# A change to a kernel

A Trainium2 kernel in Tile. Each change is traced through the code before it is run; then its result is given, and at the end why.

## The inputs

From the reference program:

~~~python
kernel_name = 'mk_gnn_ffn_d1_gnn_r8_7ced3d'
~~~

The reference program's inputs, by name, type and shape:

~~~text
x: float32 [12500, 256]
src: int32 [200000]
dst: int32 [200000]
L0_gnn_W1: float32 [256, 256]
L0_gnn_b1: float32 [256]
L0_gnn_W2: float32 [256, 256]
L0_gnn_b2: float32 [256]
L0_gnn_W3: float32 [256, 256]
L0_gnn_b3: float32 [256]
L0_ffn_attention_mask: float32 [8, 1, 1, 512]
L0_ffn_wr: float32 [256, 1]
L0_ffn_br: float32 [1]
L0_ffn_w1: float32 [256, 1024]
L0_ffn_b1: float32 [1024]
L0_ffn_w2: float32 [1024, 256]
L0_ffn_b2: float32 [256]
~~~

## The kernel

This version passes the check below. Parts that the changes do not touch are left out, as marked.

~~~python
import math
from contextlib import ExitStack
import concourse.bass as bass
import concourse.tile as tile
from concourse import mybir
from concourse._compat import with_exitstack
from concourse.bass import ds
F32 = mybir.dt.float32
BF16 = mybir.dt.bfloat16
I32 = mybir.dt.int32
AF = mybir.ActivationFunctionType
OP = mybir.AluOpType
AX = mybir.AxisListType
DVE = mybir.EngineType.DVE
P = 128
N = 12500
D = 256
E = 200000
H = 4 * D
NB = (N + P - 1) // P
TAIL = N - (NB - 1) * P
GT = 4
GE = GT * P
NT = (E + P - 1) // P
NG = (NT + GT - 1) // GT
TC = (NT + P - 1) // P
UG = (E + NB * (GE - 1)) // GE
UT = UG * GT
# ... lines 29 to 33 left out
GP = 8
GQ = (NG + GP - 1) // GP
GC = P // GP
# ... lines 37 to 39 left out
SC = 32
# ... lines 41 to 44 left out
HOT = NP * WB
PASSES = (3, NP, 2)
BUILT = (3, 1, 0)
# ... lines 48 to 50 left out
U = P // 2
CHUNKS = (128, 128, 24, 10, 6, 4) + 10 * (2,)
PAIRED = 5
# ... lines 54 to 65 left out
R = 16
KEPT = 88
YB = 9
PARTS = 3
# ... lines 70 to 89 left out
):
# ... lines 91 to 93 left out
    const = ctx.enter_context(tc.tile_pool(name="const", bufs=1))
    small = ctx.enter_context(tc.tile_pool(name="small", bufs=2))
    dram = ctx.enter_context(tc.tile_pool(name="dram", bufs=1, space=bass.MemoryType.DRAM))
    slots = dram.tile([P * UT, 2], I32, name="slots")
    counts = [dram.tile([NS, P, 2 * WB, HB * U], BF16, name=f"counts{p}") for p in range(NP)]
# ... lines 99 to 103 left out
    iota = const.tile([P, P], F32, name="iota")
    nc.gpsimd.iota(iota, pattern=[[1, P]], base=0, channel_multiplier=0, allow_small_or_imprecise_dtypes=True)
    iota_h = const.tile([P, P], BF16, name="iota_h")
    nc.vector.tensor_copy(iota_h, iota)
    iota_g = const.tile([P, P, GT], BF16, name="iota_g")
    nc.vector.tensor_copy(iota_g, iota[:, :, None].to_broadcast([P, P, GT]))
    col_less = const.tile([P, P], F32, name="col_less")
    nc.gpsimd.iota(col_less, pattern=[[1, P]], base=0, channel_multiplier=-1, allow_small_or_imprecise_dtypes=True)
    pcol = const.tile([P, 1], F32, name="pcol")
    nc.gpsimd.iota(pcol, pattern=[[0, 1]], base=0, channel_multiplier=1, allow_small_or_imprecise_dtypes=True)
    ident = const.tile([P, P], F32, name="ident")
    nc.vector.tensor_scalar(ident, col_less, 0.0, None, op0=OP.is_equal)
    before = const.tile([P, P], F32, name="before")
    nc.vector.tensor_scalar(before, col_less, 0.0, None, op0=OP.is_gt)
    ones = const.tile([P, P], F32, name="ones")
    nc.vector.memset(ones, 1.0)
    eps = const.tile([P, 1], F32, name="eps")
    nc.vector.memset(eps, EPS)
    mean = const.tile([P, NB], F32, name="mean")
    rstd = const.tile([P, NB], F32, name="rstd")
    weight = const.tile([P, NB], F32, name="weight")
    dis = const.tile([P, NB], F32, name="dis")
    of_graph = ExitStack()
    graph = of_graph.enter_context(tc.tile_pool(name="graph", bufs=1))
    idx = graph.tile([P, UT], I32, name="idx")
    lo = graph.tile([P, UT], BF16, name="lo")
    here = graph.tile([P, UG], F32, name="here")
    there = graph.tile([P, UG], F32, name="there")
    block_at = graph.tile([1, UG], I32, name="block_at")
    ring_at = graph.tile([1, NG], I32, name="ring_at")
    cnt = graph.tile([P, NB], F32, name="cnt")
    unruly = graph.tile([1, 1], I32, name="unruly")
    bad = const.tile([P, 9], F32, name="bad")
    nc.vector.memset(bad, 0.0)
    begin = graph.tile([P, HOT], I32, name="begin")
# ... lines 139 to 150 stand in the diff
    nc.vector.tensor_scalar(odd_i, prow, 1, None, op0=OP.bitwise_and)
    odd = graph.tile([P, 1], F32, name="odd")
    nc.vector.tensor_copy(odd, odd_i)
    odd_at = graph.tile([P, 1], F32, name="odd_at")
    nc.vector.tensor_scalar(odd_at, odd, float(NB), None, op0=OP.mult)
    own_half = graph.tile([P, P], F32, name="own_half")
    nc.vector.tensor_scalar(own_half, iota, float(U), None, op0=OP.is_ge)
    nc.vector.tensor_scalar(own_half, own_half, odd, None, op0=OP.is_equal)
    pair = graph.tile([P, U], F32, name="pair")
    half_row = graph.tile([P, 1], F32, name="half_row")
    nc.vector.tensor_tensor(half_row, pcol, odd, OP.subtract)
    nc.vector.tensor_scalar(half_row, half_row, 0.5, None, op0=OP.mult)
    nc.vector.tensor_scalar(pair, iota[:, :U], half_row, None, op0=OP.is_equal)
    layer_w = ((gw1, gb1), (gw2, gb2), (gw3, gb3))
    def layer_product(pool, i):
        wt = pool.tile([P, DC, D], F32, name="gw", bufs=1)
        nc.scalar.dma_start(wt, layer_w[i][0].rearrange("(c p) f -> p c f", p=P))
        return wt
    def on_all(pool, v, n, name):
        t = pool.tile([P, n], F32, name=name, bufs=1)
        nc.scalar.dma_start(t, rows(v, n))
        return t
    def groups():
        b = 0
        while b < NB:
            n = min(GB, NB - b)
            if b + n == NB and TAIL < P and n > 1:
                n -= 1
            yield b, n
            b += n
# ... lines 181 to 216 left out
    def in_lanes(steps):
        lanes = []
        steps = iter(steps)
        while True:
            lanes = [lane for lane in lanes if next(lane, "end") != "end"]
            lane = next(steps, None)
            if lane is not None:
                next(lane)
                lanes.append(lane)
            elif not lanes:
                break
    of_first = ExitStack()
    first_pool = of_first.enter_context(tc.tile_pool(name="first", bufs=2))
    x_all = first_pool.tile([P, NB + 1, D], F32, name="x_all", bufs=1)
    CC = (GQ + GC - 1) // GC
    first_of = first_pool.tile([P, CC], I32, name="first_of", bufs=1)
    nc.vector.memset(first_of, 0)
    with nc.allow_non_contiguous_dma(reason="one target of each group"):
# ... lines 235 to 245 left out
    dt = first_pool.tile([P, TC * P], F32, name="dt", bufs=1)
    sf = first_pool.tile([P, TC, P], F32, name="sf", bufs=1)
    high = first_pool.tile([P, GT, GQ * GP], BF16, name="high", bufs=1)
    digit = first_pool.tile([P, GT, GQ * GP], BF16, name="digit", bufs=1)
    nc.gpsimd.memset(high, -1.0)
# ... lines 251 to 258 left out
    nc.vector.tensor_scalar(own_group, iota[:, :GP], p_f[:, 0:1], None, op0=OP.is_equal)
    own_digit = first_pool.tile([P, 16], F32, name="own_digit", bufs=1)
    nc.vector.tensor_scalar(own_digit, iota[:, :16], p_f[:, 1:2], None, op0=OP.is_equal)
# ... lines 262 to 264 left out
    with ExitStack() as s:
        edges = s.enter_context(tc.tile_pool(name="tiles", bufs=1))
        psum = s.enter_context(tc.tile_pool(name="ps_tiles", bufs=2, space=bass.MemoryType.PSUM))
        nc.gpsimd.memset(lo, -1.0)
        of = []
        full = TC * P if E == TC * P * P else (TC - 1) * P
        for k, (v, fill) in enumerate(((dst, -1), (src, 0))):
            raw = edges.tile([P, TC, P], I32, name=f"raw{k}")
            if full < NT:
                nc.gpsimd.memset(raw[:, TC - 1, :], fill)
            nc.sync.dma_start(raw[:, : full // P, :], v[: full * P].rearrange("(c t e) -> t c e", t=P, e=P))
            more = E // P - full
            if more:
                nc.sync.dma_start(
                    raw[:more, TC - 1, :], v[full * P : (full + more) * P].rearrange("(t e) -> t e", e=P)
                )
            if ER:
                nc.sync.dma_start(
                    raw[more : more + 1, TC - 1, :ER], v[E - ER : E].rearrange("(t e) -> t e", t=1)
                )
            rawf = edges.tile([P, TC, P], F32, name=f"rawf{k}") if k == 0 else sf
            (nc.vector if k == 0 else nc.gpsimd).tensor_copy(rawf, raw)
            of.append(rawf)
        load_x(x_all)
        for c in range(0, TC, 4):
            n = min(4, TC - c)
# ... lines 291 to 296 left out
        di = edges.tile([P, TC * P], I32, name="di")
# ... lines 298 to 300 left out
        hi_i = edges.tile([P, NG * GT], I32, name="hi_i")
        nc.vector.memset(hi_i[:, NT:], -1)
        nc.vector.tensor_scalar(hi_i[:, :NT], li, 3, None, op0=OP.logical_shift_right)
        by_place = lambda t: t.rearrange("p (g j) -> p j g", j=GT)
        nc.vector.tensor_copy(high[:, :, :NG], by_place(hi_i))
        lo_i = edges.tile([P, NG * GT], I32, name="lo_i")
# ... lines 307 to 309 left out
        if ER:
            no = edges.tile([P, 1], F32, name="no")
            nc.vector.tensor_scalar(no, dt[:, NT - 1 : NT], 0.0, float(2 * P), op0=OP.min, op1=OP.mult)
            at = (NT - 1) % GT
            nc.vector.tensor_tensor(
                high[:, at, NG - 1 : NG], high[:, at, NG - 1 : NG], no, OP.add
# ... lines 316 to 326 left out
    for first in range(0, FROM_DVE, 26):
        end = min(first + 26, FROM_DVE)
        of_x.append((first, end, *first_stats(first_pool, x_all, first, end), OP.add))
    def last_stats():
# ... lines 331 to 337 left out
        of_x.append((FROM_DVE, NB, mv[:, :, 0], sd, OP.subtract))
    sq = graph.tile([P, NB], F32, name="sq")
# ... lines 340 to 342 left out
    with ExitStack() as s:
        hot = s.enter_context(tc.tile_pool(name="hot0", bufs=2))
        edges = s.enter_context(tc.tile_pool(name="count", bufs=1))
# ... lines 346 to 348 left out
        nc.vector.tensor_copy(iota_q, iota[:, :16, None].to_broadcast([P, 16, GP]))
# ... lines 350 to 352 left out
        for q0, q1 in ((0, half), (half, GQ)):
            n = q1 - q0
            for j in range(GT):
                of_q = lambda t: t[:, j, q0 * GP : q1 * GP].rearrange("p (q g) -> p q g", g=GP)[:, :, None, :]
                t_h = hot.tile([P, GQ - half, 16, GP], BF16, name="t_h")
                nc.vector.tensor_tensor(
                    t_h[:, :n], of_q(high).to_broadcast([P, n, 16, GP]),
                    iota_q[:, None, :, :].to_broadcast([P, n, 16, GP]), OP.is_equal,
                )
                t_d = hot.tile([P, GQ - half, GP, GP], BF16, name="t_d")
                nc.vector.tensor_tensor(
                    t_d[:, :n], of_q(digit).to_broadcast([P, n, GP, GP]),
                    iota_q[:, None, :GP, :].to_broadcast([P, n, GP, GP]), OP.is_equal,
                )
                for k in range(n):
                    q = q0 + k
                    nc.tensor.matmul(
# ... lines 370 to 372 left out
                        stop=(j == GT - 1 and (q % per_bank == per_bank - 1 or q == GQ - 1)),
# ... lines 374 to 376 left out
        per = edges.tile([P, CC, P], F32, name="per")
# ... lines 378 to 380 left out
        for c in range(CC):
            k0, n = c * GC, min(GC, GQ - c * GC)
            own = hot.tile([P, GC * GP, GP], F32, name="own_c", bufs=1)
            nc.vector.tensor_tensor(
                own[:, : n * GP, :], flat[:, k0 : k0 + n].rearrange("p k d g -> p (k d) g"),
                own_group[:, None, :].to_broadcast([P, n * GP, GP]), OP.mult,
            )
            of_c = hot.tile([P, GC, GP], F32, name="of_c")
            nc.vector.tensor_reduce(
                of_c[:, :n].rearrange("p k d -> p (k d)"), own[:, : n * GP, :], AX.X, OP.add
            )
            wide = hot.tile([P, GC, 16, GP], F32, name="wide")
            nc.vector.tensor_tensor(
                wide[:, :n], of_c[:, :n, None, :].to_broadcast([P, n, 16, GP]),
                own_digit[:, None, :, None].to_broadcast([P, n, 16, GP]), OP.mult,
# ... lines 396 to 401 left out
            nc.vector.tensor_copy(per[:, c, :], p_per[:, c, :])
        low = edges.tile([P, CC], I32, name="low")
        nc.vector.tensor_scalar(low, first_of, P - 1, None, op0=OP.bitwise_and)
        lowf = edges.tile([P, CC], F32, name="lowf")
        nc.vector.tensor_copy(lowf, low)
# ... lines 407 to 412 left out
        for g in range(CC):
            for k, op in ((0, OP.is_ge), (1, OP.is_lt)):
                at = edges.tile([P, NB], F32, name=f"at_b{g}{k}")
                nc.vector.tensor_scalar(at, iota[:, :NB], blkf[:, k, g : g + 1], None, op0=OP.is_equal)
                part = edges.tile([P, P], F32, name=f"part{g}{k}")
                nc.vector.tensor_scalar(part, iota, lowf[:, g : g + 1], None, op0=op)
                parts[g, k] = at, part
        pdeg = pairs_of.rearrange("p m k d g -> p (m k d g)")[:, :NB]
        for g in range(CC):
            for k in range(2):
                at, part = parts[g, k]
                nc.vector.tensor_tensor(part, part, per[:, g, :], OP.mult)
                nc.tensor.matmul(pdeg, part, at, start=(g == 0 and k == 0), stop=(g == CC - 1 and k == 1))
# ... lines 426 to 428 left out
    def group_starts(work, psum):
        p0 = psum.tile([P, NG], F32, name="p0")
        nc.tensor.matmul(p0, ones[0:1, :], dt[0:1, 0 : NG * GT : GT], start=True, stop=True)
# ... lines 432 to 436 left out
        nc.vector.tensor_scalar(block_at[:, :NG], b0, float(NB - 1), float(D), op0=OP.min, op1=OP.mult)
        slot_b = work.tile([1, NG], I32, name="slot_b")
        nc.vector.tensor_scalar(slot_b, b0, R - 1, None, op0=OP.bitwise_and)
        nc.vector.tensor_scalar(ring_at, slot_b, float(D), None, op0=OP.mult)
# ... lines 441 to 446 left out
        nc.vector.tensor_scalar(there[:, :NG], rf, pcol, None, op0=OP.is_gt)
        yield
        for c in range(0, TC, 4):
            n = min(4, TC - c)
# ... lines 451 to 458 left out
        far = work.tile([P, NG, GT], F32, name="far")
        nc.vector.tensor_tensor(
            far, dt[:, : NG * GT].rearrange("p (g t) -> p g t", t=GT),
            p0[:, :, None].to_broadcast([P, NG, GT]), OP.subtract,
# ... lines 463 to 465 left out
        nc.vector.scalar_tensor_tensor(farf, farf, -float(P - 1), farf, op0=OP.add, op1=OP.mult)
        if NT < NG * GT:
# ... lines 468 to 471 left out
        nc.vector.tensor_reduce(bad[:, 0:1], farf, AX.X, OP.max)
# ... lines 473 to 476 left out
        for e in sorted(set(ends)):
            if groups_done(e) < NG:
                nc.vector.memset(least[:, groups_done(e) : groups_done(e) + 1], float(e * P))
        nc.vector.tensor_tensor(least, p0[0:1, :], least, OP.is_lt)
        nc.vector.tensor_reduce(bad[0:1, 8:9], least, AX.X, OP.max)
        yield
        for k, h in enumerate(sorted(set(PASSES))):
            t = first_group(h * WB) * GT
            nc.vector.tensor_scalar(bad[:, 2 + k : 3 + k], dt[:, t - 1 : t], float(h * WB * P), None, op0=OP.is_ge)
        yield
    def sort_edges():
        with ExitStack() as s:
            edges = s.enter_context(tc.tile_pool(name="edges", bufs=1))
            hot = s.enter_context(tc.tile_pool(name="hot", bufs=2))
            work = s.enter_context(tc.tile_pool(name="work", bufs=2))
            slot = edges.tile([P, UT, 2], I32, name="slot")
# ... lines 493 to 514 left out
            if ER:
                sent = edges.tile([P, 1], F32, name="sent")
                nc.vector.tensor_scalar(sent, pcol, float(ER), float(2 * NB), op0=OP.is_ge, op1=OP.mult)
# ... lines 518 to 521 left out
            def one_hot(of, c, n, width, name):
                t = hot.tile([P, HC if name != "rank" else RC, width], BF16, name=f"oh_{name}")
                nc.vector.tensor_tensor(
                    t[:, :n, :],
                    of[:, c : c + n, None].to_broadcast([P, n, width]),
                    iota_h[:, None, :width].to_broadcast([P, n, width]),
                    OP.is_equal,
# ... lines 529 to 531 left out
            with tc.tile_pool(name="ps_deg", bufs=1, space=bass.MemoryType.PSUM) as psum:
# ... lines 533 to 543 left out
                nc.vector.tensor_scalar(n_i[:NB], pn[:NB], float(GE - 1), None, op0=OP.add)
# ... lines 545 to 550 left out
                nc.vector.tensor_scalar(base, pb, float(GE), None, op0=OP.mult)
# ... lines 552 to 556 left out
                nc.gpsimd.iota(past, pattern=[[1, UG]], base=0, channel_multiplier=0, allow_small_or_imprecise_dtypes=True)
# ... lines 558 to 560 left out
                nc.vector.tensor_scalar(block_at, pu, float(NB - 1), float(D), op0=OP.min, op1=OP.mult)
            nc.vector.memset(here, 1.0)
            nc.vector.memset(there, 0.0)
            psum = s.enter_context(tc.tile_pool(name="ps_sort", bufs=2, space=bass.MemoryType.PSUM))
            def rank(c, n, base, pos):
                oh = one_hot(hi, c, n, NB, "rank")
                pr = psum.tile([P, RC + 1, NB], F32, name="pr")
                nc.tensor.matmul(
                    pr[:, : n + 1, :], ones[0:1, :], base[:, None, :].to_broadcast([1, n + 1, NB]), start=True, stop=False
# ... lines 570 to 574 left out
                nc.scalar.copy(nxt, pr[0:1, n, :])
                own = hot.tile([P, RC, NB], F32, name="own")
                nc.vector.tensor_tensor(own[:, :n, :], pr[:, :n, :], oh[:, :n, :], OP.mult)
                nc.vector.tensor_reduce(pos, own[:, :n, :], AX.X, OP.add)
                return nxt
            scattered = []
            def scatter(c, n, pos):
                pi = hot.tile([P, 3, SC], I32, name="pi")
# ... lines 583 to 585 left out
                at = hot.tile([P, SC], I32, name="at")
                nc.vector.scalar_tensor_tensor(
                    at[:, :n], pi[:, 1, :n], float(UT), pi[:, 2, :n], op0=OP.mult, op1=OP.add
                )
                for j in range(n):
                    m = ER if c + j == EC else P
                    st = nc.gpsimd.indirect_dma_start(
                        out=slots,
                        out_offset=bass.IndirectOffsetOnAxis(ap=at[:m, j : j + 1], axis=0),
# ... lines 595 to 599 left out
                    scattered.append(st.ins.name)
            for c in range(0, NCOL, SC):
                n = min(SC, NCOL - c)
                pos = hot.tile([P, SC], F32, name="pos")
# ... lines 604 to 613 left out
    def begins(work, psum):
# ... lines 615 to 618 left out
        pa = psum.tile([P, HOT], F32, name="pa_b")
        nc.tensor.matmul(pa, before, cnt[:, :HOT], start=True, stop=False)
        nc.tensor.matmul(pa, total[:NB].to_broadcast([NB, P]), before[:NB, :HOT], start=False, stop=True)
        yield
        reach = work.tile([P, HOT], F32, name="reach")
        nc.vector.tensor_scalar(reach, pa, float(E - P * len(CHUNKS)), None, op0=OP.is_gt)
        nc.vector.tensor_reduce(bad[:, 4:5], reach, AX.X, OP.max)
        nc.vector.tensor_scalar(begin, pa, float(E - P * len(CHUNKS)), None, op0=OP.min)
        for c in range(1, len(CHUNKS)):
            nc.vector.tensor_scalar(more_at[:, c - 1 : c], begin[:, 0:1], float(c * P), None, op0=OP.add)
        yield
        cap = work.tile([P, HOT], F32, name="cap")
        nc.vector.memset(cap[:, 1:PAIRED], float(P))
        nc.vector.memset(cap[:, PAIRED:], float(U))
        have = work.tile([P, len(CHUNKS)], F32, name="have")
        for c, m in enumerate(CHUNKS):
            nc.vector.memset(have[:, c : c + 1], float(m))
        yield
        nc.vector.tensor_scalar(have, have, pcol, float(P), op0=OP.is_gt, op1=OP.mult)
        nc.vector.tensor_reduce(cap[:, 0:1], have, AX.X, OP.add)
        over = work.tile([P, HOT], F32, name="over")
        nc.vector.tensor_scalar(cap[:, 0:1], cap[:, 0:1], -1.0, None, op0=OP.add)
        nc.vector.tensor_tensor(over, cnt[:, :HOT], cap, OP.is_gt)
        nc.vector.tensor_reduce(bad[:, 5:6], over, AX.X, OP.max)
# ... lines 643 to 650 left out
    def sums_of(i, b, n, work, sums):
# ... lines 652 to 659 left out
        at = b % R if kind == "ring" else b
        nc.vector.tensor_tensor(own[:, :n, :], own[:, :n, :], t[:, at : at + n, :], OP.add)
        if kind == "ring" and at == 0:
# ... lines 663 to 666 left out
    def next_rows(i, b, n, pools, sums):
        work, turn, prod, w = pools
# ... lines 669 to 692 left out
        else:
            nc.scalar.copy(zt[:, :n], pt[:, :n])
# ... lines 695 to 709 left out
        nc.scalar.copy(parts[:, :n, 0, :], own[:, :n, :])
# ... lines 711 to 713 left out
        nc.scalar.copy(parts[:, :n, 1, :], rest[:, :n, :])
# ... lines 715 to 725 left out
    def first_table_beside(w, of):
        with ExitStack() as s:
            pools = (*after_pools(s, 3, 2), {"w": w})
            work = s.enter_context(tc.tile_pool(name="starts", bufs=1))
            psum = s.enter_context(tc.tile_pool(name="ps_starts", bufs=1, space=bass.MemoryType.PSUM))
            def steps():
                for k, (b, n) in enumerate(pairs(0)):
# ... lines 733 to 740 left out
    def last_rows(b, n, pools, sums, ffn_work, kept, kept_rows, ffns):
        work, turn, prod, w = pools
# ... lines 743 to 750 left out
        keep = kept is not None and b >= KEPT
        both = kept.tile([P, n, 2, D], F32, name=f"both{b}") if keep else ffn_work.tile([P, 2, 2, D], F32, name="both", bufs=3)
# ... lines 753 to 784 left out
        zt = kept.tile([P, DC, n, P], F32, name=f"zt{b}") if keep else ffn_work.tile([P, DC, 2, P], F32, name="zt", bufs=3)
        nc.scalar.copy(zt[:, :, :n, :], pt[:, :, :n, :])
        ffns.append((b, n, zt, both, keep))
        if keep:
            kept_rows[b] = n, both
        yield
    def ffn_rows(b, n, zt, both, keep, w, work, prod):
        ht = work.tile([P, HK, 2 * P], F32, name="ht")
        for k0 in range(0, HK, 2):
            ph = prod.tile([P, 2, 2 * P], F32, name="ph3", bufs=2)
            for k in range(k0, k0 + 2):
                for c in range(DC):
                    nc.tensor.matmul(
                        ph[:, k - k0, : n * P], w["1"][:, c, k * P : (k + 1) * P], zt[:, c, :n, :],
                        start=(c == 0), stop=(c == DC - 1),
                    )
                nc.scalar.activation(
                    ht[:, k, : n * P], ph[:, k - k0, : n * P], AF.Gelu_apprx_tanh, bias=w["b1"][:, k : k + 1]
                )
            yield
        py = prod.tile([P, 2, D], F32, name="py", bufs=1)
# ... lines 806 to 815 left out
        if not keep:
# ... lines 817 to 825 left out
    def sum_groups(i, g0, g1, last, to, msg, work, psum, beside=None):
        kind, t = to
        tf = t.rearrange("p b d -> p (b d)")
        for g in range(g0, g1):
            if (g - g0) % VG == 0:
                n = min(VG, g1 - g)
                row, most = (ring_at, R - 1) if kind == "ring" else (block_at, NB - 1)
                _, at = nc.values_load_multi_w_load_instructions(
# ... lines 834 to 836 left out
                    max_val=most * D,
                    skip_runtime_bounds_check_because="never negative, and held to the last block",
                )
            u = g * GT
            tiles = min(GT, last - u)
            m = []
            for j in range(tiles):
                m.append(msg.tile([P, PARTS * D], BF16, name="m"))
                nc.gpsimd.indirect_dma_start(
                    out=m[j],
                    out_offset=None,
                    in_=tables[i],
                    in_offset=bass.IndirectOffsetOnAxis(ap=idx[:, u + j : u + j + 1], axis=0),
                )
            oh = work.tile([P, P, GT], BF16, name="oh")
            nc.vector.tensor_tensor(oh, lo[:, None, u : u + GT].to_broadcast([P, P, GT]), iota_g, OP.is_equal)
            if (g - g0) % 2 == 0:
                pm2 = psum.tile([P, 2, D], F32, name="pm")
            pm = pm2[:, (g - g0) % 2, :]
            for j in range(tiles):
                for k in range(PARTS):
                    nc.tensor.matmul(
                        pm, oh[:, :, j], m[j][:, k * D : (k + 1) * D],
                        start=(j == 0 and k == 0), stop=(j == tiles - 1 and k == PARTS - 1),
                    )
                if beside is not None and j < tiles - 1:
                    beside(g, (g - g0 + (j + 1) / tiles) / (g1 - g0))
            b = at[(g - g0) % VG]
            under_way[0] = g
            for mask, o in ((here, 0), (there, D)):
                sums = tf[:, ds(b + o, D)]
                nc.vector.scalar_tensor_tensor(sums, pm, mask[:, g : g + 1], sums, op0=OP.mult, op1=OP.add)
            under_way[0] = g + 1
# ... lines 870 to 878 stand in the diff
        return [s.enter_context(p) for p in (
            tc.tile_pool(name="rows", bufs=5), tc.tile_pool(name="cols", bufs=2), tc.tile_pool(name="back", bufs=1),
            tc.tile_pool(name="ps_hot", bufs=1, space=bass.MemoryType.PSUM),
        )]
    def build_cost(p):
        cost = 0
        for w in range(p * WB, (p + 1) * WB):
            cost += 2 * (len(CHUNKS) if w == 0 else 1)
            cost += sum(CHUNKS) if w == 0 else P if w < PAIRED else U
        return cost
    def build_counts(p, turn, work, keep, hot, unit, ps_u):
        if True:
            def listed(w, c, m, keys):
                paired = w >= PAIRED
                raw = work.tile([P, P], I32, name="raw_l")
                at = begin[:m, w : w + 1] if c == 0 else more_at[:m, c - 1 : c]
                nc.gpsimd.indirect_dma_start(
                    out=raw[:m, :], out_offset=None, in_=edge_at,
                    in_offset=bass.IndirectOffsetOnAxis(ap=at, axis=1),
                )
                part = work.tile([P, 2, P], I32, name="part_l")
                nc.vector.tensor_scalar(part[:m, 0, :], raw[:m, :], P - 1, None, op0=OP.bitwise_and)
                nc.vector.tensor_scalar(part[:m, 1, :], raw[:m, :], 7, None, op0=OP.logical_shift_right)
                f = work.tile([P, 2, P], F32, name="f_l")
                valid = work.tile([P, P], F32, name="valid_l")
                if paired:
                    for k in range(2):
                        nc.vector.tensor_scalar(
                            valid[:, k * U : (k + 1) * U], iota[:, :U], deg_odd[:, k, w : w + 1], None, op0=OP.is_lt
                        )
                    half = lambda t: t[:, None, :U].to_broadcast([P, 2, U])
                    by = lambda t: t.rearrange("p (k s) -> p k s", k=2)
                    nc.vector.scalar_tensor_tensor(
                        by(f[:, 0, :]), half(part[:, 0, :]), 1.0, by(valid), op0=OP.add, op1=OP.mult
                    )
                    nc.vector.scalar_tensor_tensor(
                        by(f[:, 1, :]), half(part[:, 1, :]), odd_at, by(own_half), op0=OP.add, op1=OP.mult
                    )
                else:
                    limit = work.tile([P, 1], F32, name="limit_l")
                    nc.vector.tensor_scalar(limit, deg_of[:, w : w + 1], -float(c * P), None, op0=OP.add)
                    nc.vector.tensor_scalar(valid, iota, limit, None, op0=OP.is_lt)
                    nc.vector.scalar_tensor_tensor(
                        f[:m, 0, :], part[:m, 0, :], 1.0, valid[:m, :], op0=OP.add, op1=OP.mult
                    )
                    nc.vector.tensor_copy(f[:m, 1, :], part[:m, 1, :])
                pl = turn.tile([P, 2, P], F32, name="pt")
                n = U if paired else m
                by_node = pair if paired else ident
                for k in range(2):
                    nc.tensor.matmul(pl[:, k, :n], f[:m, k, :], by_node[:m, :n], start=True, stop=True)
                nc.vector.tensor_copy(keys, pl[:, :, :n])
            for w in range(p * WB, (p + 1) * WB):
# ... lines 932 to 973 stand in the diff
                        a.rearrange("p (c n) j -> p c (n j)", c=NS),
                    )
    def hot_pass(i, p, turn, dones, rows_p, cols_p, back, ps):
        if True:
            sums = [ps.tile([P, WB * P], F32, name=f"sum{h}") for h in range(2)]
            t_cols = {}
            def load(c):
                if c < NS:
                    t_cols[c] = cols_p.tile([P, 2 * WB, HB, U], BF16, name="t_cols")
                    nc.sync.dma_start(t_cols[c].rearrange("p u n j -> p u (n j)"), counts[p][c])
            load(0)
            for c in range(NS):
                load(c + 1)
                for n in range(HB):
                    t_row = rows_p.tile([P, PARTS * D], BF16, name="t_row")
                    b = c * HB + n
                    nc.sync.dma_start(t_row, tables[i][b * P : (b + 1) * P, :])
                    for h in range(2):
                        for part in range(PARTS):
                            f = part * D + h * P
                            nc.tensor.matmul(
                                sums[h], t_row[:, f : f + P], t_cols[c][:, :, n, :],
                                start=(b == 0 and part == 0), stop=(b == NB - 1 and part == PARTS - 1),
                            )
                        yield 2
            for h in range(2):
                turned = back.tile([P, WB * P], F32, name=f"turned{h}")
                nc.scalar.copy(turned, sums[h])
                sums[h] = turned
                yield 2
            for k in range(0, WB, 2):
                pk = turn.tile([P, 2, DC, P], F32, name="pt")
                for j in range(2):
                    for h in range(2):
                        nc.tensor.transpose(pk[:, j, h, :], sums[h][:, (k + j) * P : (k + j + 1) * P], ident)
                done = dones.tile([P, 2, D], F32, name="done")
                nc.vector.tensor_copy(done.rearrange("p n d -> p (n d)"), pk.rearrange("p n c d -> p (n c d)"))
                yield 2
                yield (p * WB + k, 2, ("whole", done))
    def sorted_check():
        with tc.tile_pool(name="order", bufs=1) as work:
            two = []
            full = (TC - 1) * P
            for k, fill in ((0, -1), (1, N)):
                t = work.tile([P, TC, P], I32, name=f"order{k}")
                nc.vector.memset(t[:, TC - 1, :], fill)
                v = dst[k:E]
                nc.sync.dma_start(t[:, : TC - 1, :], v[: full * P].rearrange("(c t e) -> t c e", t=P, e=P))
                left = E - k - full * P
                m = left // P
                nc.sync.dma_start(
                    t[:m, TC - 1, :], v[full * P : (full + m) * P].rearrange("(t e) -> t e", e=P)
                )
                if left > m * P:
                    nc.sync.dma_start(
                        t[m : m + 1, TC - 1, : left - m * P], v[(full + m) * P : E - k].rearrange("(t e) -> t e", t=1)
                    )
                two.append(t)
            down = work.tile([P, TC, P], F32, name="down")
            nc.vector.tensor_tensor(down, two[0], two[1], OP.is_gt)
            yield 4
            nc.vector.tensor_reduce(bad[:, 1:2], down.rearrange("p c e -> p (c e)"), AX.X, OP.max)
            yield 4
    def layer_pools(s, bufs):
        msg = s.enter_context(tc.tile_pool(name="msg", bufs=bufs))
        work = s.enter_context(tc.tile_pool(name="ohs", bufs=5))
        psum = s.enter_context(tc.tile_pool(name="ps_sum", bufs=2, space=bass.MemoryType.PSUM))
        return msg, work, psum
    def after_pools(s, bufs=1, banks=1):
        work = s.enter_context(tc.tile_pool(name="after", bufs=bufs))
        turn = s.enter_context(tc.tile_pool(name="ps_turn", bufs=banks, space=bass.MemoryType.PSUM))
        prod = s.enter_context(tc.tile_pool(name="ps_prod", bufs=banks, space=bass.MemoryType.PSUM))
        return work, turn, prod
    def ffn_pools(s):
        return s.enter_context(tc.tile_pool(name="ffn", bufs=1)), s.enter_context(
            tc.tile_pool(name="ps_ffn", bufs=1, space=bass.MemoryType.PSUM)
        )
    def layer_weights(s, i):
        pool = s.enter_context(tc.tile_pool(name=f"weights{i}", bufs=1))
        w = {"b": on_all(pool, layer_w[i][1], D, "gb")}
        if i < 2:
            w["w"] = layer_product(pool, i + 1)
        else:
            w["r"] = on_all(pool, wr, D, "wrt")
            w["b2"] = on_all(pool, b2, D, "b2t")
            w["1"] = pool.tile([P, DC, H], F32, name="w1t")
            nc.scalar.dma_start(w["1"], w1.rearrange("(c p) h -> p c h", p=P))
            w["2"] = pool.tile([P, HK, D], F32, name="w2t")
            nc.scalar.dma_start(w["2"], w2.rearrange("(c p) d -> p c d", p=P))
            w["b1"] = pool.tile([P, HK], F32, name="b1t")
            nc.scalar.dma_start(w["b1"], b1.rearrange("(c p) -> p c", p=P))
        return w
    def layer(i):
        hot_blocks = PASSES[i] * WB
        g_first = first_group(hot_blocks)
        waiting = [(groups_done(b + n), b, n, ("ring", ring)) for b, n in pairs(hot_blocks)]
        made = BUILT[i]
        before_now = sum(BUILT[:i])
        junk = (hot_blocks - R // 2, R // 2)
        lower[g_first] = max(lower.get(g_first, 0), junk[0])
        with ExitStack() as s:
            w = layer_weights(s, i)
            kept = s.enter_context(tc.tile_pool(name="kept", bufs=1)) if i == 2 else None
            of_ffn = ffn_pools(s) if i == 2 else None
            ffns = []
            ffn = []
            under_ffn = []
            kept_rows = {}
            h = ExitStack()
            dones = (s if i < 2 else h).enter_context(tc.tile_pool(name="dones", bufs=WB))
# ... lines 1084 to 1090 stand in the diff
                passes = list(range(PASSES[i]))
                ready = before_now
                side = sorted_check() if i == 1 else None
                while passes or builds:
                    b = p = None
                    b_cost = p_cost = 0
                    if builds:
                        k, b_cost = builds.pop(0)
                        b = build_counts(k, mine[1], *for_build)
                    if passes and passes[0] < ready:
                        k = passes.pop(0)
                        p_cost = pass_cost
                        p = hot_pass(i, k, mine[1], dones, *for_pass)
                    done_b = done_p = 0
                    while b is not None or p is not None:
                        if p is None or (b is not None and done_b * p_cost <= done_p * b_cost):
                            step = next(b, None)
                            if step is None:
                                b = None
                                ready += 1
                                continue
                            done_b += step
                            yield step
                        else:
                            step = next(p, None)
                            if step is None:
                                p = None
                            elif isinstance(step, tuple):
                                waiting.append((0, *step))
                            else:
                                done_p += step
# ... lines 1122 to 1125 left out
            cost = PASSES[i] * pass_cost + sum(build_cost(before_now + k) for k in range(made)) + (8 if i == 1 else 0)
# ... lines 1127 to 1131 left out
            def after(b, n, sums):
                return next_rows(i, b, n, mine, sums) if i < 2 else last_rows(b, n, mine, sums, of_ffn[0], kept, kept_rows, ffns)
            def go_on(g, most=1):
                for lane in list(lanes):
                    if next(lane, "end") == "end":
                        lanes.remove(lane)
                if len(lanes) < most:
                    ready = next((x for x in waiting if x[0] <= g), None)
                    if ready is not None:
                        waiting.remove(ready)
                        lanes.append(after(*ready[1:]))
                        next(lanes[-1])
            def ffn_on(all_of_them=False):
                if not ffn:
# ... lines 1146 to 1149 left out
                    ffn.append(ffn_rows(*k, w, *of_ffn))
                    under_ffn.append(k)
# ... lines 1152 to 1155 left out
            def beside(g, share):
# ... lines 1157 to 1162 left out
                while done < min(1.0, share / (0.88 if i < 2 else 0.55)) * cost:
                    step = next(it, None)
                    if step is None:
                        break
# ... lines 1167 to 1182 left out
            else:
# ... lines 1184 to 1186 left out
                with ExitStack() as t:
                    left = list(waiting)
                    h.close()
                    mine = (*after_pools(t, 2, 2), w)
                    in_lanes(after(b, n, of) for _, b, n, of in left)
    def ring_check(work):
        bound = work.tile([1, 2, NG], F32, name="bound")
        nc.gpsimd.memset(bound[:, 0, :], float(NB * D))
        nc.gpsimd.memset(bound[:, 1, :], -1.0)
        for g, b in upper.items():
            if b < NB:
                nc.gpsimd.memset(bound[:, 0, g : g + 1], float((b - 1) * D))
        for g, b in lower.items():
            nc.gpsimd.memset(bound[:, 1, g : g + 1], float(b * D))
        for k, op in enumerate((OP.is_gt, OP.is_lt)):
            nc.vector.tensor_tensor(bound[:, k, :], block_at[:, :NG], bound[:, k, :], op)
        nc.vector.tensor_reduce(bad[0:1, 7:8], bound.rearrange("p k g -> p (k g)"), AX.X, OP.max)
    def any_order():
        sort_edges()
        degrees_done()
        with ExitStack() as s:
            whole = s.enter_context(tc.tile_pool(name="whole", bufs=1)).tile([P, NB + 1, D], F32, name="acc")
            load_x(whole)
            with tc.tile_pool(name="first2", bufs=2) as work:
# ... lines 1211 to 1214 left out
            for i in range(3):
                with ExitStack() as t:
# ... lines 1217 to 1219 left out
                        sum_groups(i, 0, UG, UT, ("all", whole), *layer_pools(u, 12))
                    mine = (*after_pools(t, 1 if i == 2 else 2, 1 if i == 2 else 2), w)
                    if i == 2:
                        of_ffn = ffn_pools(t)
                        for b, n in pairs(0):
                            ffns = []
                            for _ in last_rows(b, n, mine, ("all", whole), of_ffn[0], None, None, ffns):
# ... lines 1227 to 1229 left out
                    else:
                        in_lanes(next_rows(i, b, n, mine, ("all", whole)) for b, n in pairs(0))
        choose_and_add(lambda: False, {}, list)
    def choose_and_add(beside, kept_rows, waiting):
        with ExitStack() as s:
            sel = s.enter_context(tc.tile_pool(name="sel", bufs=1))
            psum = s.enter_context(tc.tile_pool(name="ps_sel", bufs=1, space=bass.MemoryType.PSUM))
            work = s.enter_context(tc.tile_pool(name="add", bufs=YB))
# ... lines 1238 to 1246 left out
            in_hbm = list(ahead)
# ... lines 1248 to 1255 left out
            key = sel.tile([P, NB], I32, name="key")
            nc.vector.tensor_tensor(key, bits, sign, OP.bitwise_xor)
            half = sel.tile([P, 2, NB], I32, name="half")
            nc.vector.tensor_scalar(half[:, 0, :], key, 16, None, op0=OP.logical_shift_right)
            nc.vector.tensor_scalar(half[:, 1, :], key, 0xFFFF, None, op0=OP.bitwise_and)
# ... lines 1261 to 1264 left out
            if TAIL < P:
                valid = sel.tile([P, 1], F32, name="valid")
                nc.vector.tensor_scalar(valid, pcol, float(TAIL), None, op0=OP.is_lt)
# ... lines 1268 to 1271 left out
            def count(keys, than, op):
                hit = small.tile([P, NB], F32, name="hit")
                own = small.tile([P, 1], F32, name="own")
                nc.vector.tensor_scalar(hit, keys, than, None, op0=op, op1=OP.add, accum_out=own)
# ... lines 1276 to 1278 left out
            def kth(keys, k, name):
                cur = sel.tile([P, 1], F32, name=f"cur_{name}")
                nc.vector.memset(cur, 0.0)
                for bit in (12, 8, 4, 0):
                    own = small.tile([P, 15], F32, name="own15")
                    to = small.tile([P, 15], F32, name="to")
                    nc.vector.tensor_scalar(to, iota_1f[:, :15], float(1 << bit), cur, op0=OP.mult, op1=OP.add)
                    for j in range(15):
                        hit = small.tile([P, NB], F32, name="hit")
                        nc.vector.tensor_scalar(
                            hit, keys, to[:, j : j + 1], None, op0=OP.is_ge, op1=OP.add, accum_out=own[:, j : j + 1]
# ... lines 1290 to 1297 left out
                    nc.vector.scalar_tensor_tensor(cur, step, float(1 << bit), cur, op0=OP.mult, op1=OP.add)
# ... lines 1299 to 1304 left out
            nc.vector.tensor_scalar(iota_1f, iota[:, :16], 1.0, None, op0=OP.add)
            chi = kth(khi, float(KSEL), "hi")
            k_lo = left(float(KSEL), count(khi, chi, OP.is_gt), "k_lo")
            same = sel.tile([P, NB], F32, name="same")
            nc.vector.tensor_scalar(same, khi, chi, None, op0=OP.is_equal)
# ... lines 1310 to 1312 left out
            k_tie = left(k_lo, count(klo, clo, OP.is_gt), "k_tie")
            tie = sel.tile([P, NB], F32, name="tie")
            nc.vector.tensor_scalar(tie, klo, clo, None, op0=OP.is_equal)
# ... lines 1316 to 1321 left out
            nc.tensor.matmul(prior, n_tie[:NB].to_broadcast([NB, P]), before[:NB, :NB], start=False, stop=True)
# ... lines 1323 to 1325 left out
            for k, c in ((khi, chi), (klo, clo)):
                more = sel.tile([P, NB], F32, name="more")
                nc.vector.tensor_scalar(more, k, c, None, op0=OP.is_gt)
# ... lines 1329 to 1338 left out
            for k, (b, n) in enumerate(in_hbm):
# ... lines 1340 to 1350 left out
    with tc.tile_pool(name="ring", bufs=1) as of_ring:
# ... lines 1352 to 1355 left out
    with tc.tile_pool(name="flag", bufs=1) as work, tc.tile_pool(
        name="ps_flag", bufs=1, space=bass.MemoryType.PSUM
    ) as psum:
        any_bad = work.tile([P, 1], F32, name="any_bad")
        nc.vector.tensor_reduce(any_bad, bad, AX.X, OP.max)
        nc.vector.tensor_scalar(any_bad, any_bad, 0.0, None, op0=OP.is_gt)
# ... lines 1362 to 1374 left out
def kernel(**inputs):
# ... lines 1376 to 1380 left out
    for name in _INS:
# ... lines 1382 to 1385 left out
        args.append(nc.dram_tensor(f"in_{name}_dram", a.shape, mybir.dt.from_np(a.dtype), kind="ExternalInput").ap())
    args.append(nc.dram_tensor("out_0_dram", (N, D), F32, kind="ExternalOutput").ap())
# ... lines 1388 to 1391 left out
~~~

## The check

Each version is built for the chip and then run in the instruction-level simulator with its race detector on. The run must end, and the outputs must be finite and agree with the reference within bounds. A version can fail by a data race, a semaphore race, a deadlock, NaN or inf, wrong values, a read of memory that it has not written, or a refusal by the build. The simulator fills memory that was never written with NaN and refuses most reads of bytes that still belong to an earlier tile. Tile gives a tile its slot at its first write; tiles of one tag take their slots in the order in which the code first writes them, while other ready work may be reordered; a deadlock over slots is found when the kernel is built. The race detector takes semaphore waits and drains, with what follows from them, as order. Queue order serves between TensorE's matmuls and transposes, except in the row-tile case below; on another engine it does not order a compute instruction's write after an earlier compute instruction's read, whatever the distance. It also counts as data races, when nothing orders them, two engines on one PSUM bank and 32-partition quadrant, reads included; two matmuls from different row tiles of one tiling mode into one bank and quadrant; and two Pool instructions in which different Q7 cores both read or both write the same 16 partitions, the cores being counted from each operand's start partition. A wait on an engine's compute instruction covers its earlier compute instructions. Most reads of SBUF or PSUM bytes last written under another tensor's name are refused, padding included.

## Change 1, to the kernel above

~~~diff
--- before.py
+++ after.py
@@ -139,12 +139,12 @@
     more_at = graph.tile([P, len(CHUNKS) - 1], I32, name="more_at")
     deg_of = graph.tile([P, HOT], F32, name="deg_of")
     deg_odd = graph.tile([P, 2, HOT], F32, name="deg_odd")
-    iota_1 = graph.tile([P, P], BF16, name="iota_1")
-    nc.vector.tensor_scalar(iota_1, iota, 1.0, None, op0=OP.add)
-    iota_2 = graph.tile([P, 2 * NB], BF16, name="iota_2")
-    by_parity = iota_2.rearrange("p (n k) -> p n k", k=2)
-    nc.vector.tensor_copy(by_parity[:, :, 0], iota[:, :NB])
-    nc.vector.tensor_scalar(by_parity[:, :, 1], iota[:, :NB], float(NB), None, op0=OP.add)
+    iota_1 = graph.tile([P, P, GT], BF16, name="iota_1")
+    nc.vector.tensor_scalar(iota_1, iota[:, :, None].to_broadcast([P, P, GT]), 1.0, None, op0=OP.add)
+    iota_2 = graph.tile([P, 2 * NB, GT], BF16, name="iota_2")
+    by_parity = iota_2.rearrange("p (n k) g -> p n k g", k=2)
+    nc.vector.tensor_copy(by_parity[:, :, 0, :], iota[:, :NB, None].to_broadcast([P, NB, GT]))
+    nc.vector.tensor_scalar(by_parity[:, :, 1, :], by_parity[:, :, 0, :], float(NB), None, op0=OP.add)
     prow = graph.tile([P, 1], I32, name="prow")
     nc.vector.tensor_copy(prow, pcol)
     odd_i = graph.tile([P, 1], I32, name="odd_i")
@@ -870,9 +870,9 @@
             if beside is not None:
                 beside(g + 1, (g + 1 - g0) / (g1 - g0))
     edge_at = bass.AP(tensor=src.tensor, offset=src.offset, ap=[[E, 1], [1, E]])
-    def build_pools(s):
+    def build_pools(s, bufs):
         return [s.enter_context(p) for p in (
-            tc.tile_pool(name="list", bufs=2), tc.tile_pool(name="keys", bufs=2), tc.tile_pool(name="hots", bufs=6),
+            tc.tile_pool(name="list", bufs=2), tc.tile_pool(name="keys", bufs=2), tc.tile_pool(name="hots", bufs=bufs),
             tc.tile_pool(name="unit", bufs=2), tc.tile_pool(name="ps_unit", bufs=2, space=bass.MemoryType.PSUM),
         )]
     def pass_pools(s):
@@ -932,42 +932,49 @@
                 paired = w >= PAIRED
                 chunks = CHUNKS if w == 0 else (U if paired else P,)
                 first_col = [sum(chunks[:c]) for c in range(len(chunks))]
-                keys = keep.tile([P, 2, sum(chunks)], F32, name="keys0" if w == 0 else "keys", bufs=1 if w == 0 else 2)
+                keys = keep.tile([P, 2, sum(chunks)], BF16, name="keys0" if w == 0 else "keys", bufs=1 if w == 0 else 2)
                 for c, m in enumerate(chunks):
                     listed(w, c, P if paired else m, keys[:, :, first_col[c] : first_col[c] + m])
                     yield 2
-                width = 2 * NB if paired else NB
+                per = 2 if paired else 1
+                width = per * NB
+                values = iota_2 if paired else iota_g
                 for h in range(2):
                     a = unit.tile([P, NB, U], BF16, name="a")
-                    for j in range(0, U, 4):
-                        pa = ps_u.tile([P, NB, 4], F32, name="pa")
-                        most = 1
-                        for k in range(0, 4, width // NB):
-                            node = h * U + j + k
-                            col = node * NB // width
-                            cs = [c for c, m in enumerate(chunks) if col < m]
-                            most = max(most, len(cs))
-                            for c in cs:
-                                at = first_col[c] + col
-                                low = hot.tile([P, P], BF16, name="low_h")
-                                nc.vector.tensor_scalar(low, iota_1, keys[:, 0, at : at + 1], None, op0=OP.is_equal)
-                                high = hot.tile([P, 2 * NB], BF16, name="high_h")
-                                nc.vector.tensor_scalar(
-                                    high[:, :width], (iota_2 if paired else iota_h)[:, :width],
-                                    keys[:, 1, at : at + 1], None, op0=OP.is_equal,
+                    for j in range(0, U, GT * per):
+                        col = (h * U + j) // per
+                        places = []
+                        for c, m in enumerate(chunks):
+                            n = min(GT, m - col)
+                            if n <= 0:
+                                break
+                            at = first_col[c] + col
+                            key = lambda k, v: keys[:, k, None, at : at + n].to_broadcast([P, v, n])
+                            low = hot.tile([P, P, GT], BF16, name="low_h")
+                            nc.vector.tensor_tensor(low[:, :, :n], key(0, P), iota_1[:, :, :n], OP.is_equal)
+                            high = hot.tile([P, 2 * NB, GT], BF16, name="high_h")
+                            nc.vector.tensor_tensor(
+                                high[:, :width, :n], key(1, width), values[:, :width, :n], OP.is_equal
+                            )
+                            places.append((n, low, high))
+                            yield 0
+                        for k0 in range(0, GT, GT // per):
+                            pa = ps_u.tile([P, NB, 4], F32, name="pa")
+                            for k in range(k0, k0 + GT // per):
+                                mine = [(low, high) for n, low, high in places if k < n]
+                                for c, (low, high) in enumerate(mine):
+                                    nc.tensor.matmul(
+                                        pa[:, :, (k - k0) * per : (k - k0 + 1) * per], low[:, :, k], high[:, :width, k],
+                                        start=(c == 0), stop=(c == len(mine) - 1),
+                                    )
+                                    yield 1
+                            nc.scalar.copy(a[:, :, j + k0 * per : j + k0 * per + 4], pa)
+                            if len(places) > 2:
+                                top = hot.tile([P, 1], F32, name="top")
+                                nc.vector.tensor_reduce(top, pa.rearrange("p n j -> p (n j)"), AX.X, OP.max)
+                                nc.vector.scalar_tensor_tensor(
+                                    bad[:, 6:7], top, 255.0, bad[:, 6:7], op0=OP.is_gt, op1=OP.max
                                 )
-                                nc.tensor.matmul(
-                                    pa[:, :, k : k + width // NB], low, high[:, :width],
-                                    start=(c == 0), stop=(c == len(cs) - 1),
-                                )
-                                yield 1
-                        nc.scalar.copy(a[:, :, j : j + 4], pa)
-                        if most > 2:
-                            top = hot.tile([P, 1], F32, name="top")
-                            nc.vector.tensor_reduce(top, pa.rearrange("p n j -> p (n j)"), AX.X, OP.max)
-                            nc.vector.scalar_tensor_tensor(
-                                bad[:, 6:7], top, 255.0, bad[:, 6:7], op0=OP.is_gt, op1=OP.max
-                            )
                     nc.vector.tensor_tensor(a[:, w, :], a[:, w, :], ident[:, h * U : (h + 1) * U], OP.add)
                     nc.sync.dma_start(
                         counts[w // WB][:, :, w % WB * 2 + h, :].rearrange("c l x -> l c x"),
@@ -1084,7 +1091,7 @@
             mine = (*after_pools(h), w)
             pools = layer_pools(h, (30, 30, 20)[i])
             for_pass = pass_pools(h)
-            for_build = build_pools(h) if made else None
+            for_build = build_pools(h, (6, 2)[i]) if made else None
             pass_cost = 4 * NB + 4 + WB
             def all_parts():
                 builds = [(before_now + k, build_cost(before_now + k)) for k in range(made)]
~~~

### Trace

1. The diff, hunk by hunk.
   - Graph constants: `iota_1` grows from [P,P] to [P,P,GT] BF16 (256 to 1024 bytes a partition). `iota_2` grows from [P,2*NB] to [P,2*NB,GT] (392 to 1568 bytes), filled through the 4-D view `by_parity`.
   - `build_pools(s, bufs)`: pool "hots" takes its slot count as an argument. Its tags are `low_h`, `high_h` and `top`.
   - `build_counts`: `keys` becomes BF16. `low_h` becomes [P,P,GT] and `high_h` [P,2*NB,GT], built by `tensor_tensor` for up to four columns. The tiles of all chunks are gathered in `places` before any matmul. Matmuls loop over k, then over chunks. The copy to `a` and the `top` check move into the k0 loop, and a `yield 0` is added.
   - `layer`: `build_pools(h, (6, 2)[i])`.

2. Constants. NB = (12500+127)//128 = 98. `by_parity` is [P,98,2,4]. `by_parity[:, :, 0, :]` is [P,98,4], written with 0..97 from `iota[:, :NB, None].to_broadcast([P, NB, GT])`. The next line reads that half, adds 98.0 and writes the other half, giving 98..195. Are these exact in BF16? Integers up to 256 are exact with an 8-bit significand. `iota_1` holds 1..128. Both operands are in SBUF, the read and written halves are disjoint, and the read half is written one line earlier under the same name. Closed.

3. `keys` in BF16. Key 0 is (src & 127)+1 times a 0/1 mask, at most 128. Key 1 is src>>7, at most 97, or that plus `odd_at`, at most 195. Each column of `pl` is one selected value, since `ident` or `pair` picks one row. The copy `nc.vector.tensor_copy(keys, pl[:, :, :n])` casts PSUM fp32 to SBUF BF16, which is legal on VectorE, and the values are exact.

4. New operands. `keys[:, k, None, at : at + n].to_broadcast([P, v, n])` goes from [P,1,n] to [P,v,n], matching `iota_1[:, :, :n]` and `values[:, :width, :n]`. `values` for an unpaired w is `iota_g`, [P,128,4], of which 98 rows are used; a copy fills it in the const section. The lambda reads `at` and `n` within the same trip, so late binding does no harm. Both SBUF inputs start at partition 0. Closed by the shapes.

5. Index arithmetic, paired case. per = 2 and j runs 0, 8, ..., 56. For h = 0, col = 0, 4, ..., 28; for h = 1, col = 32, ..., 60. The single chunk has 64 columns, so n = 4 throughout. k0 takes 0 and 2; each `pa` is filled at columns 0:2 and 2:4 and goes to `a[:, :, j : j+4]`, then `a[:, :, j+4 : j+8]`. The last trip, j = 56, writes up to column 63. The matmul gives 98*2 = 196 columns, equal to width. Coverage is complete.

6. Index arithmetic, unpaired w > 0. per = 1, j runs 0, 4, ..., 60, and col = h*64+j reaches 124 with n = min(4, 128-124) = 4. k0 takes only 0. One `low` and one `high` per trip, followed by four matmuls, so the slots turn over freely. Layer 1 has `before_now` = 3, so it builds only w >= 3*WB. There, too, each trip has one chunk, and bufs = 2 suffices.

7. Index arithmetic, w = 0, pass p = 0 in layer 0 (`BUILT` gives layer 0 three builds, from k = 0). CHUNKS is (128, 128, 24, 10, 6, 4) plus ten 2s, which makes 16 chunks. First trip, h = 0, j = 0: col = 0, and n = min(4, m) is 4 for the first six chunks and 2 for the last ten. None is <= 0, so `break` is never taken. `places` receives 16 entries.
   At col = 4 the chunks with m > 4 are 128, 128, 24, 10 and 6, so five entries. At col = 8 there are four, with n = 2 for the chunk of 10. At col = 64 there are two.

8. How many slots do those 16 entries have? Layer 0 passes bufs = 6, so tags `low_h` and `high_h` have six slots each. In the removed code each `low`/`high` pair was followed at once by its own single matmul, so a slot came free after that matmul and a row of 16 chunks streamed through six slots. Now `places.append((n, low, high))` keeps all 16 alive until the k loop, which is written after the chunk loop.

9. Does the seventh `low` have a way to its slot? Its first write, the `tensor_tensor` for c = 6, needs one of low 0..5 released. A release waits for every accessor of that tile. Low 0's accessors include the matmuls at k = 0, 1, 2 and 3, because its n is 4. The same holds for chunks 1..5, all with n = 4.
   The matmul order in the code is k outer, c inner: k = 0 takes c = 0..15, and only then does k = 1, c = 0 come. At k = 0, c = 6 the matmul reads low 6, which is not yet written. Hence low 6 waits for low 0's release, that waits for matmul (k = 1, c = 0) and later ones, those stand behind matmul (k = 0, c = 6), and that waits for low 6.

10. Could the cycle break by reordering the matmuls, running k = 0..3 on c = 0..5 first? All of them write one `pa`, [P,98,4] F32 = 1568 bytes, which is one bank. The addresses of different k are interleaved words in it. Tile keeps dependencies by bank within a tensor, with queue order for two TensorE instructions, so k = 1 stays behind k = 0's accumulation.
    Were that order relaxed, `start=(c == 0)` at k = 1 would clear the whole bank's written bits while group k = 0 was still open. The Trainium skill's PSUM page says such a second first-matmul makes the earlier group's next matmul overwrite its partial sum. A legal order therefore needs each k group finished first, and that needs all 16 `low` tiles at once.

11. Could the generator's interleaving help? Nothing traced between the chunks reads low 0..5. Their matmuls are traced only after the chunk loop ends. The other users of "hots" are only the builds' other trips and `top`, a separate tag. `high_h` has the same shortage, again 16 tiles against six slots. The cycle stands.

12. Remaining places. The step of 0 adds nothing to `done_b`; `yield step` passes 0 on and the generator advances each time, so there is no endless loop. `top` runs under `len(places) > 2`, as `most > 2` did for these columns, and reads the whole of `pa`. Every k has at least the first chunk, so all four columns are written with start and stop.

13. Space. "hots" in layer 0 gains about 11.6 KiB and the constants 1.9 KiB, while `keys0` and `keys` lose 2.3 KiB. The total hangs on sizes in lines left out (WB, HB, ring, the after tiles) and cannot be formed. Layer 1, which also opens the `order` tiles, gains under 1 KiB in net terms apart from the constants. Nothing printed shows an overflow.

14. Weighing. Values, shapes, indices and engine operands close. The certain fault is step 9: on the first trip of w = 0, sixteen live tiles of one tag meet six slots, and their readers cannot start freeing them. It does not depend on data or timing and is met when the kernel is scheduled, before any simulation. An unseen space overflow is only possible. The forecast is a slot deadlock found by the build.

Verdict before the run: it deadlocks (chance of passing: 4 in 100).

### Result

The version deadlocked.

~~~text
DeadlockException: Deadlock detected!
Tile t_row_7307 (needed by I-7308, InstDMACopy from kernel.py::997) is waiting for a slot of tag 't_row' (without tag= or offset=, a tile's tag is its name) of pool 'rows' (bufs=5); all of that tag's slots are held by t_row_7128, t_row_7152, t_row_7196, t_row_7234, t_row_7263.
Tile low_h_2945 (needed by I-2946, InstTensorTensor from kernel.py::954) is waiting for a slot of tag 'low_h' (without tag= or offset=, a tile's tag is its name) of pool 'hots' (bufs=6); all of that tag's slots are held by low_h_2921, low_h_2925, low_h_2929, low_h_2933, low_h_2937, low_h_2941.
Tile high_h_2947 (needed by I-2948, InstTensorTensor from kernel.py::956) is waiting for a slot of tag 'high_h' (without tag= or offset=, a tile's tag is its name) of pool 'hots' (bufs=6); all of that tag's slots are held by high_h_2923, high_h_2927, high_h_2931, high_h_2935, high_h_2939, high_h_2943.
Tile keys_6278 (needed by I-6296, InstTensorCopy from kernel.py::930) is waiting for a slot of tag 'keys' (without tag= or offset=, a tile's tag is its name) of pool 'keys' (bufs=2); all of that tag's slots are held by keys_4705, keys_5503.
Tile f_l_9661 (needed by I-9665, InstTensorScalarPtr from kernel.py::911) is waiting for a slot of tag 'f_l' (without tag= or offset=, a tile's tag is its name) of pool 'list' (bufs=2); all of that tag's slots are held by f_l_7108, f_l_8762.
Tile part_l_11457 (needed by I-11458, InstTensorScalarPtr from kernel.py::900) is waiting for a slot of tag 'part_l' (without tag= or offset=, a tile's tag is its name) of pool 'list' (bufs=2); all of that tag's slots are held by part_l_10558, part_l_9658.
Tile valid_l_11461 (needed by I-11462, InstTensorScalarPtr from kernel.py::906) is waiting for a slot of tag 'valid_l' (without tag= or offset=, a tile's tag is its name) of pool 'list' (bufs=2); all of that tag's slots are held by valid_l_10562, valid_l_9662.
[cut]
~~~

## Trying a fix

Step 9 found it. `low_h_2945` and `high_h_2947` are the seventh pair; `low_h_2921` to `low_h_2941` and `high_h_2923` to `high_h_2943` fill the six slots of 'hots' while sixteen chunks wait in `places`. The waits on `t_row`, `keys` and the 'list' tiles likely follow; the message is cut.

~~~diff
--- before.py
+++ after.py
@@ -950,4 +950,7 @@
                                 break
                             at = first_col[c] + col
+                            if c >= 6:
+                                places.append((n, at, None, None))
+                                continue
                             key = lambda k, v: keys[:, k, None, at : at + n].to_broadcast([P, v, n])
                             low = hot.tile([P, P, GT], BF16, name="low_h")
@@ -957,13 +960,26 @@
                                 high[:, :width, :n], key(1, width), values[:, :width, :n], OP.is_equal
                             )
-                            places.append((n, low, high))
+                            places.append((n, at, low, high))
                             yield 0
                         for k0 in range(0, GT, GT // per):
                             pa = ps_u.tile([P, NB, 4], F32, name="pa")
                             for k in range(k0, k0 + GT // per):
-                                mine = [(low, high) for n, low, high in places if k < n]
-                                for c, (low, high) in enumerate(mine):
+                                mine = [(at, low, high) for n, at, low, high in places if k < n]
+                                for c, (at, low, high) in enumerate(mine):
+                                    if low is None:
+                                        low_k = hot.tile([P, P], BF16, name="low_1", bufs=2)
+                                        nc.vector.tensor_tensor(
+                                            low_k, keys[:, 0, at + k : at + k + 1].to_broadcast([P, P]),
+                                            iota_1[:, :, 0], OP.is_equal,
+                                        )
+                                        high_k = hot.tile([P, NB], BF16, name="high_1", bufs=2)
+                                        nc.vector.tensor_tensor(
+                                            high_k, keys[:, 1, at + k : at + k + 1].to_broadcast([P, NB]),
+                                            values[:, :NB, 0], OP.is_equal,
+                                        )
+                                    else:
+                                        low_k, high_k = low[:, :, k], high[:, :width, k]
                                     nc.tensor.matmul(
-                                        pa[:, :, (k - k0) * per : (k - k0 + 1) * per], low[:, :, k], high[:, :width, k],
+                                        pa[:, :, (k - k0) * per : (k - k0 + 1) * per], low_k, high_k,
                                         start=(c == 0), stop=(c == len(mine) - 1),
                                     )
~~~

At column 0 only chunks 0 to 5 stay alive, six tiles for six slots. The ten short chunks stream one column at a time through `low_1` and `high_1`, each pair freed by the matmul that follows it. Each accumulation group keeps its order. Later trips hold at most five chunks. The new tags take about 0.9 KiB per partition in layer 0. The main risk is a space total with the new tags, or a second slot cycle that this deadlock hid. Chance of passing: 77 in 100.

The patched version passed the check.

The run confirms that resident tiles for chunks 0 to 5, with the rest streamed, remove the slot cycle and fit the memory; the patched version was not run on a chip. The patch cures the fault and leaves `low_h` and `high_h` at six slots each. It gives up the change's builds of two columns at once for the ten two-column chunks on the first trip.

## Why change 1 failed

The deciding rule comes from the message and Tile's slot handling: a slot comes free only after all readers of its tile, and tiles of one tag are first written in code order. Before the change, each pair's only reader was the single matmul written directly after it, so six slots served any number of chunks.

On a chip. The build stops while the instructions are being ordered, so no program exists and nothing reaches a chip.

The trace in hindsight. The forecast was right. Steps 8 and 9 decided it, on the counts of step 7, which agree with the code: six chunks exceed 3, so n = 4 for them and 2 for the last ten; at col = 4 five entries remain, at col = 8 four, at col = 64 two.

Two side claims are false, and neither bears on the verdict. Step 3 says that `pair` picks one row, but `half_row` is p // 2, so column q of `pair` is 1 in rows 2q and 2q+1; it is the masks on the two halves of `f`, such as `own_half`, that leave one of the two values. Step 13's gain of about 11.6 KiB for "hots" is, with slots padded to 32 bytes, 6 * (768 + 1152) = 11520 bytes, about 11.25 KiB.

Step 10 leaned on Tile's ordering within one bank to rule out a reordering; the deadlock settles that doubt. Step 13 left the space total open because it rested on sizes left out. The patched version keeps six slots of the enlarged tiles, adds two small tags and passes, so the space suffices.

To carry over. When a change gathers tiles of one tag in a list and consumes them in a later loop, count the tiles live at the widest trip against `bufs`, and check whether the last reader of every held slot stands behind a reader of a tile that has no slot yet.
